# A change to a kernel

A Trainium2 kernel in raw Bass. Each change is traced through the code before it is run; then its result is given, and at the end why.

## The inputs

From the reference program:

~~~python
kernel_name = 'mk_flamingo_gated_d2_seqx_r4_0b75fa'
~~~

The reference program's inputs, by name, type and shape:

~~~text
x: float32 [2, 1024, 256]
ctx_1024: float32 [2, 77, 256]
mask_BxSxS2_bk1: bool [2, 1024, 77]
mask_BxS2_bk1: bool [2, 77]
g_xattn: float32 [2]
g_ffn: float32 [2]
L0_xattn_wq: float32 [16, 256, 64]
L0_xattn_bq: float32 [16, 64]
L0_xattn_wk: float32 [16, 256, 64]
L0_xattn_bk: float32 [16, 64]
L0_xattn_wv: float32 [16, 256, 64]
L0_xattn_bv: float32 [16, 64]
L0_xattn_wo: float32 [1024, 256]
L0_xattn_bo: float32 [256]
L0_ffn_cn_w1: float32 [256, 256]
L0_ffn_cn_b1: float32 [256]
L0_ffn_cn_w2: float32 [256, 128]
L0_ffn_cn_b2: float32 [128]
L0_ffn_cn_w3: float32 [128, 64]
L0_ffn_cn_b3: float32 [64]
L0_ffn_cn_w4: float32 [64, 1]
L0_ffn_cn_b4: float32 [1]
L0_ffn_gc_w1: float32 [256, 128]
L0_ffn_gc_b1: float32 [128]
L0_ffn_gc_w2: float32 [128, 64]
L0_ffn_gc_b2: float32 [64]
L0_ffn_gc_w3: float32 [64, 1]
L0_ffn_gc_b3: float32 [1]
L0_ffn_adaptive_range: float32 [1]
L1_xattn_Wq: float32 [256, 256]
L1_xattn_Wk: float32 [256, 256]
L1_xattn_Wv: float32 [256, 256]
L1_xattn_Wo: float32 [256, 256]
L1_ffn_w_router: float32 [256, 8]
L1_ffn_w1: float32 [8, 256, 512]
L1_ffn_w3: float32 [8, 256, 512]
L1_ffn_w2: float32 [8, 512, 256]
L1_ffn_ws1: float32 [256, 512]
L1_ffn_ws3: float32 [256, 512]
L1_ffn_ws2: float32 [512, 256]
~~~

## The kernel

This version passes the check below. Parts that the changes do not touch are left out, as marked.

~~~python
from contextlib import ExitStack
import concourse.bass as bass
from concourse import mybir
P = 128
B, S, D = 2, 1024, 256
T = B * S // P
TB = T // B
KD = D // P
NK = 77
H = 16
DK = 64
HD = D // H
PAIRS = H // 2
PW = 2 * NK
HK = H * NK
HALF = HK // 2
KC = (HK + P - 1) // P
LASTK = HK - (KC - 1) * P
# ... lines 19 to 26 stand in the diff
NG = B * S // G4
NE = 8
F = 512
FC = F // P
GROUPS = [0, 8, 4, 12]
SLOTS = 2 * B * S // P + NE - 1
# ... lines 33 to 39 stand in the diff
U32 = mybir.dt.uint32
ALU = mybir.AluOpType
ACT = mybir.ActivationFunctionType
AX = mybir.AxisListType
C_ID = 0
C_UP = C_ID + P
C_BD = C_UP + P
# ... lines 47 to 51 left out
C_TK = C_SG + 1
C_SP = C_TK + T
C_N = C_SP + 1
V_GX, V_GF, V_AR, V_GB3, V_CB4 = 0, 2, 4, 5, 6
V_CB1, V_CB2, V_CB3, V_GB1, V_GB2 = 7, 9, 10, 11, 12
V_BK, V_BV, V_BQ = 13, 21, 29
V_N = 37
def heads_of(c):
    last = min(c * P + P, HK) - 1
    return c * P // NK, last // NK - c * P // NK + 1
class Chain:
    def __init__(self, eng, sem):
        self.eng, self.sem, self.base, self.n = eng, sem, 0, 0
    def __call__(self, ins):
        ins.then_inc(self.sem, 1)
        self.n += 1
        self.eng.wait_ge(self.sem, self.base + self.n)
    def mark(self, ins):
        ins.then_inc(self.sem, 1)
        self.n += 1
    def sync(self):
        self.eng.wait_ge(self.sem, self.base + self.n)
    def enter(self, turn, each):
        self.at = self.n + (self.base if isinstance(self.base, int) else 0)
# ... lines 76 to 79 left out
def after(eng, sem, value):
    if not isinstance(value, int) or value > 0:
        eng.wait_ge(sem, value)
# ... lines 83 to 87 left out
def spread(ap, axis, shape):
    return ap.unsqueeze(axis).to_broadcast(shape)
def build(nc, x, ctxT, maskT, mask1, consts, small, wk0, wv0, wq0T, wo0, bo0, cw1, cw2, cw3, cw4,
          gw1, gw2, gw3, wq1, wk1, wv1, wo1, wr, w1, w3, w2, ws1, ws3, ws2, out, dbg=None):
    st = ExitStack()
    with st:
# ... lines 94 to 97 left out
        ps = st.enter_context(nc.psum_tensor("ps", [P, 8, 512], F32))
        xs = sb("x_rows", [T, D])
        con = sb("consts_sb", C_N)
        par = sb("params_sb", V_N)
        ctx = sb("ctx_sb", [KD, B * NK])
        early = sb("early", 2 * NE * KD * F)
        middle = sb("middle", NE * FC * D + T * RW)
        work = sb("work", 7392)
# ... lines 106 to 109 left out
        stats = sb("stats", [T, 6]); mv = sb("mean_var", [T, 2])
        vare = sb("var_eps", T); rstd = sb("rstd", T); mhalf = sb("minus_half", T)
        mx = sb("maxes", H); den = sb("den", H); rden = sb("rden", H)
        gate = sb("gates", 4); gw = sb("gate_work", 8)
        ones_bf = sb("ones_bf", P, BF16)
        up_bf = sb("upper_bf", P, BF16)
# ... lines 116 to 118 left out
        def cut(region, at, shape):
            n = 1
            for s in shape:
                n *= s
            v = region[:, at:at + n]
            if len(shape) == 1:
                return v
            names = "abcd"[:len(shape)]
            return v.rearrange(f"p ({' '.join(names)}) -> p {' '.join(names)}", **dict(zip(names[1:], shape[1:])))
# ... lines 128 to 139 stand in the diff
        h2 = [cut(early, 10240 + 512 * p, [G4]) for p in range(2)]
        h3 = [cut(early, 11264 + 512 * p, [G4]) for p in range(2)]
        tt = [cut(early, 12288 + 512 * p, [G4]) for p in range(2)]
        cs = cut(early, 13312, [G4]); u0 = cut(early, 13824, [G4]); u1 = cut(early, 14336, [G4])
        w2s = cut(middle, 0, [NE, FC, D])
        trow = cut(middle, NE * FC * D, [T, RW])
        xn4 = trow[:, :, 0:D]
        xn = [cut(work, 256 * p, [D]) for p in range(2)]
# ... lines 148 to 159 left out
        wsum = cut(masks, 1360, [PAIRS]); shift = cut(masks, 1376, [PAIRS])
# ... lines 161 to 195 left out
        spare = work[:, 7392 - RW:7392]
        slot_meta = sb("slot_tokens", [SLOTS, 2])
# ... lines 198 to 206 stand in the diff
        r_xn r_tx r_ev r_lg r_lgc r_e r_esc r_mask r_rank r_pos r_zero r_row r_scat0 r_scat1
        s_h s_sil s_hs s_y s_res e_ld0 e_ld1 e_tx e_xt e_h e_sil e_hh e_th e_hTa e_hTv e_y e_yc e_pick e_meta e_to e_turn e_add st_out""".split()
# ... lines 209 to 212 left out
            return n // 2 % 2 + 2 * (n % 2)
        block = st.enter_context(nc.Block())
# ... lines 215 to 228 stand in the diff
                             (fw2[:], cw2.rearrange("(k p) n -> p k n", p=P)), (fw3[:], cw3), (fw4[0:64], cw4), (fw4[64:P], cw4),
                             (cb3[0:64, :], small[0:64, V_CB3:V_CB3 + 2]), (cb3[64:P, :], small[0:64, V_CB3:V_CB3 + 2]),
# ... lines 231 to 239 stand in the diff
            sp.dma_start(out[T * P:(T + 1) * P, :], spare[:, 0:D]).then_inc(q["st_out"], 16)
            sp.wait_ge(q["n_pv"], T)
            for e in range(NE):
                sp.dma_start(w2s[:, e, :, :], w2[e].rearrange("(f p) d -> p f d", p=P)).then_inc(q["ld_w2"], 16)
            sp.wait_ge(q["f_bt"], T // 2)
            for e in range(NE):
                sp.dma_start(w13[:, e, 0, :, :], w1[e].rearrange("(k p) n -> p k n", p=P)).then_inc(q["ld_w13"], 16)
                sp.dma_start(w13[:, e, 1, :, :], w3[e].rearrange("(k p) n -> p k n", p=P)).then_inc(q["ld_w13"], 16)
            sp.wait_ge(q["a_sc"], 3 * T)
            sp.dma_start(sw13[:, 0, :, :], ws1.rearrange("(k p) n -> p k n", p=P)).then_inc(q["ld_sh"], 16)
            sp.dma_start(sw13[:, 1, :, :], ws3.rearrange("(k p) n -> p k n", p=P)).then_inc(q["ld_sh"], 16)
            sp.wait_ge(q["a_pv"], T)
            sp.dma_start(sw2, ws2.rearrange("(f p) d -> p f d", p=P)).then_inc(q["ld_sh2"], 16)
            def store(o):
                sp.wait_ge(q["s_res"], 2 * o + 2)
                t = GROUPS[o]
                sp.dma_start(out[t * P:(t + 4) * P, :].rearrange("(t p) d -> p t d", p=P),
                             xs[:, t:t + 4, :]).then_inc(q["st_out"], 16)
            for o in range(NG - 2):
                store(o)
            sp.wait_ge(q["r_scat0"], T * 16)
            sp.wait_ge(q["r_scat1"], T * 16)
            def load(i, k):
# ... lines 263 to 265 left out
                sp.dma_start(xg[k], rows_in[bass.ds(s * P, P), :]).then_inc(q[f"e_ld{k}"], 16)
# ... lines 267 to 270 left out
            with sp.Fori(1, SLOTS // 2) as i:
# ... lines 272 to 275 left out
        def _(pool):
            pool.dma_start(par[:], small).then_inc(q["ld_par"], 16)
# ... lines 278 to 284 stand in the diff
            pool.wait_ge(q["ld_mask"], 32)
            nc.gpsimd.tensor_scalar(mlhs[:], mask_u8[:], BIG, -BIG, ALU.mult, ALU.add).then_inc(q["mask_done"], 1)
            pool.wait_ge(q["pool_seq"], 1)
            for n, (a, z) in enumerate(NORMS):
                pool.wait_ge(q["var_done"], n + 1)
                nc.gpsimd.tensor_tensor(quarters(rstd[:])[:, :, a:z, :], quarters(vare[:])[:, :, a:z, :],
                                        quarters(mhalf[:])[:, :, a:z, :], ALU.pow).then_inc(q["rstd_done"], 1)
# ... lines 292 to 299 left out
            def accumulate(i, k):
# ... lines 301 to 304 left out
                nc.gpsimd.tensor_tensor(turn[:], mhalf[:, 0:1], mhalf[:, 0:1], ALU.mult).then_inc(q["e_turn"], 1)
                pool.indirect_dma_start(out[:, :], bass.IndirectOffsetOnAxis(ap=to[k][:, 0:1], axis=0),
                                        yo[k], None, compute_op=ALU.add).then_inc(q["e_add"], 16)
# ... lines 308 to 316 left out
        def _(pe):
            def mm(o, l, r, start=True, stop=True, **kw):
# ... lines 319 to 335 stand in the diff
                last = mm(ps[:, (6, 7, 0)[t // 6], NK * (t % 6):NK * (t % 6) + NK],
# ... lines 337 to 369 stand in the diff
                        last = mm(ps[:, 7, PW * m:PW * m + PW], (wk1s, wv1s)[w][:, k, P * m:P * m + P], ctx[:, k, :],
                                  k == 0, k == KD - 1)
                last.then_inc(q["su1_mm"], 1)
            def su1_turn(b):
                for c in range(KC):
                    n = KC * b + c
                    after(pe, q["su1_t"], n - 1)
                    for m in halves_of(c):
                        at = ZL + c * P - HALF * m
                        last = tr(ps[:, 2 + 4 * (n % 2), P * m:P * m + P], z1[:, b, m, at:at + P])
                    last.then_inc(q["su1_tm"], 1)
# ... lines 381 to 412 left out
            def pv0(i, k):
# ... lines 414 to 416 left out
                for c in range(KC):
                    if c % 4 == 0:
                        pe.wait_ge(q["n_pt"], 3 * t + c // 4 + 1)
                    last = mm(ps[:, 6 + p, 0:D], pt[p][:, c, :], vo[:, p, c, :], c == 0, c == KC - 1)
                last.then_inc(q["n_pv"], 1)
            def step0(i, k, prev=True, nxt=True):
                scores0(i, k, prev)
                if prev:
                    trans_p(i, k - 1, "n", "_p")
                if nxt:
# ... lines 427 to 436 stand in the diff
            with pe.Fori(2, TB - 1) as i:
                step0(i, 0)
                step0(i, 1)
            step0(TB - 1, 0)
            step0(TB - 1, 1, nxt=False)
            def to_columns(n, banks):
                g = ffn_group(n)
                pe.wait_ge(q["f_xn"], 4 * n + 4)
# ... lines 445 to 460 left out
            def net3(p):
# ... lines 462 to 464 left out
                mm(ps[64:P, 3, :], fw3[:], h2[1]).then_inc(q["f_l3"], 1)
            def net4(p):
                pe.wait_ge(q["f_a3"], p + 1)
                if p in (2, 3):
                    pe.wait_ge(q["su1_dve"], p - 1)
                for k in range(2):
                    rows = slice(64 * k, 64 * k + 64)
                    mm(ps[:, 7 - 4 * k, :], fw4[rows], h3[p % 2][rows, :]).then_inc(q["f_l4"], 1)
            def to_rows(n, u, bank):
                g = ffn_group(n)
                pe.wait_ge(q["f_upd"], 2 * NG + n + 5)
                for j in range(2):
                    for m in range(KD):
                        at = P * (2 * u + j)
# ... lines 479 to 485 left out
            pe.wait_ge(q["ld_ffn"], 176)
# ... lines 487 to 528 left out
            pe.wait_ge(q["su1_dve"], 2)
# ... lines 530 to 600 left out
            pe.wait_ge(q["mrow_done"], 1)
            pe.wait_ge(q["f_res"], 4)
            pe.wait_ge(q["su1_t"], B * KC)
# ... lines 604 to 646 left out
            def router_xt(o, bank):
                pe.wait_ge(q["r_xn"], 4 * o + 4)
# ... lines 649 to 652 left out
            def logits(o, bank):
                pe.wait_ge(q["r_ev"], 2 * o + 2)
                for j in range(4):
                    at = NE * (4 * (o % 2) + j)
# ... lines 657 to 680 left out
            def s_down(o, u):
                pe.wait_ge(q["s_hs"], 4 * o + 4)
                after(pe, q["s_res"], 2 * o + u - 1)
                for j in range(2):
                    for f in range(FC):
                        at = P * (2 * u + j)
# ... lines 687 to 689 left out
            pe.wait_ge(q["ld_sh"], 32)
# ... lines 691 to 709 left out
            pe.wait_ge(q["ld_sh2"], 16)
# ... lines 711 to 782 left out
            pe.wait_ge(q["ld_w13"], 32 * NE)
            pe.wait_ge(q["ld_w2"], 16 * NE)
# ... lines 785 to 798 left out
        def _(act):
            def copy(o, i):
                return nc.scalar.activation(o, i, ACT.Copy)
# ... lines 802 to 812 stand in the diff
                act.wait_ge(q["n_seed_mm"], n + 1)
# ... lines 814 to 830 stand in the diff
                    h0, nh = heads_of(c)
                    act.wait_ge(q["su1_tm"], n + 1)
                    for m in halves_of(c):
                        a, z = max(h0, 8 * m), min(h0 + nh, 8 * m + 8)
                        src = ps[:, 2 + 4 * (n % 2), P * m + HD * (a - 8 * m):P * m + HD * (z - 8 * m)]
                        last = copy(va[:, b, c, a - h0:z - h0, 0:HD], src.rearrange("p (h d) -> p h d", d=HD))
                    last.then_inc(q["su1_t"], 1)
            def ev_xt(i, k, pre, used):
# ... lines 839 to 847 left out
                else:
                    copy(o, ps[:, 5, 0:D]).then_inc(q["a_xt"], 1)
            def ev_pt(i, k, pre, groups=(0, 1, 2)):
                t = 2 * i + k
                after(act, q[pre + "_pv"], t - 1)
                for j in groups:
                    c0, c1 = PTG[j]
                    act.wait_ge(q[pre + "_tp"], 3 * t + j + 1)
                    bank = ps[:, 3 + (k + j) % 2, :]
# ... lines 857 to 862 left out
            def exps(i, k, pre, scale):
                t = 2 * i + k
                act.wait_ge(q[pre + "_sub"], 3 * t + 3)
                nc.scalar.activation(sc[k % 2], sc[k % 2], ACT.Exp, scale=scale).then_inc(q[pre + "_exp"], 1)
            def seeds0(i, k, units):
                t = 2 * i + k
                if units[0] == 0:
                    act.wait_ge(q["n_seeds"], 3)
# ... lines 871 to 873 left out
                for u in units:
                    a, z = UNITS[u]
                    act.wait_ge(q["n_sub"], 3 * t - 2 + u)
                    copy(ps[:, u, 0:NK * (z - a)].rearrange("p (h t) -> p h t", t=NK),
                         spread(pick[:, k % 2, :], 1, [P, z - a, NK])).then_inc(q["n_seed"], 1)
            def step0(i, k, prev=True, nxt=True):
                if prev:
                    ev_pt(i, k - 1, "n")
                if nxt:
                    ev_xt(i, k + 1, "n", "n_sc")
                    seeds0(i, k + 1, (0, 1))
                exps(i, k, "n", DK ** -0.5)
# ... lines 886 to 891 stand in the diff
            step0(1, 1)
            with act.Fori(2, TB - 1) as i:
                step0(i, 0)
                step0(i, 1)
            step0(TB - 1, 0)
            step0(TB - 1, 1, nxt=False)
# ... lines 898 to 904 left out
            def act1(n, o):
                act.wait_ge(q["f_l1"], 2 * n + o + 1)
                nc.scalar.activation(h1[n % 2][:, o, :], ps[:, 4 * (n % 2) + o, :], ACT.Gelu,
                                     bias=par[:, V_CB1 + o:V_CB1 + o + 1]).then_inc(q["f_a1"], 1)
            def act2(n):
                act.wait_ge(q["f_l2"], n + 1)
                nc.scalar.activation(h2[n % 2], ps[:, 4 * (n % 2) + 2, :], ACT.Gelu,
                                     bias=par[:, V_CB2:V_CB2 + 1]).then_inc(q["f_a2"], 1)
# ... lines 913 to 915 left out
            def act4(n):
# ... lines 917 to 919 left out
                nc.scalar.activation(tt[n % 2], ps[:, 7 - 4 * (n % 2), :], ACT.Tanh, bias=hb[:, 1:2],
                                     scale=0.5).then_inc(q["f_a4"], 1)
# ... lines 922 to 932 left out
            act.wait_ge(q["ld_ffn"], 176)
# ... lines 934 to 936 left out
            nc.scalar.activation(gh1[:], ps[:, 6, 0:B], ACT.Gelu, bias=par[:, V_GB1:V_GB1 + 1]).then_inc(q["f_gact"], 1)
            act1(2, 1)
            act.wait_ge(q["f_gmm"], 2)
            nc.scalar.activation(gh2[:], ps[0:64, 6, 0:B], ACT.Gelu,
                                 bias=par[0:64, V_GB2:V_GB2 + 1]).then_inc(q["f_gact"], 1)
# ... lines 942 to 945 left out
            nc.scalar.activation(gtan[:], ps[:, 6, 0:B], ACT.Tanh, bias=hb[:, 0:1], scale=0.5).then_inc(q["f_gact"], 1)
# ... lines 947 to 960 left out
            act.wait_ge(q["ones_done"], B)
# ... lines 962 to 965 left out
            def ev_at(i, k):
# ... lines 967 to 969 left out
                copy(attT.rearrange("p k t -> p (k t)"), ps[:, 7, 0:D]).then_inc(q["a_atT"], 1)
            def ev_q(i, k):
# ... lines 972 to 974 left out
                copy(qT[k % 2].rearrange("p k t -> p (k t)"), ps[:, 5, 0:D]).then_inc(q["a_q"], 1)
            def seeds(i, k):
                t = 2 * i + k
                for u, (a, z) in enumerate(UNITS):
                    act.wait_ge(q["a_sub"], 3 * t - 2 + u)
                    copy(ps[:, u, 0:NK * (z - a)].rearrange("p (h t) -> p h t", t=NK),
                         spread(seed[:, k % 2, :], 1, [P, z - a, NK])).then_inc(q["a_seed"], 1)
# ... lines 982 to 998 left out
            copy(seed.rearrange("p b t -> p (b t)"), ps[:, 4, 0:B * NK]).then_inc(q["seed_row"], 1)
# ... lines 1000 to 1013 left out
            def ev_router(o, bank):
                for m in range(KD):
                    act.wait_ge(q["r_tx"], 2 * o + m + 1)
                    copy(xT[o][:, m, :], ps[:, bank + m, :]).then_inc(q["r_ev"], 1)
# ... lines 1018 to 1037 left out
            def e_xt(i, k):
# ... lines 1039 to 1041 left out
                copy(xgT[k % 2].rearrange("p k t -> p (k t)"), ps[:, 4, 0:D]).then_inc(q["e_xt"], 1)
            def e_ht(i, k):
# ... lines 1044 to 1046 left out
                copy(hT[k % 2][:, 0:2, :].rearrange("p f t -> p (f t)"), ps[:, 5, 0:2 * P]).then_inc(q["e_hTa"], 1)
# ... lines 1048 to 1071 left out
        def _(dve):
            v = nc.vector
            seq = Chain(dve, q["dve_seq"])
            def norm_stats(tile):
                seq.mark(v.bn_stats(stats[:, tile, :], xs[:, tile, :]))
            def norm(o, tile):
                return v.tensor_scalar(o, xs[:, tile, :], mv[:, tile, 0:1], rstd[:, tile:tile + 1]
                                       if isinstance(tile, int) else rstd[:, bass.ds(tile, 1)],
                                       ALU.subtract, ALU.mult)
            def variances(n):
                a, z = NORMS[n]
                seq.sync()
                for b in range(B):
                    for t in range(TB * b + 2 * a, TB * b + 2 * z):
                        seq.mark(v.bn_aggr(mv[:, t, :], stats[:, t, :]))
# ... lines 1087 to 1136 stand in the diff
                for b in range(B):
                    for m in range(2):
                        o = kb1[:, b, m, :] if w == 0 else z1[:, b, m, ZL:ZL + HALF]
# ... lines 1140 to 1148 stand in the diff
                for u, (a, z) in enumerate(UNITS):
                    dve.wait_ge(q[pre + "_sc"], 3 * t + u + 1)
                    n = z - a
                    src = ps[:, u, 0:NK * n].rearrange("p (h t) -> p h t", h=n)
                    seq(v.tensor_reduce(mx[:, a:z], src, AX.X, ALU.max))
                    v.tensor_tensor(sc[k % 2][:, NK * a:NK * z].rearrange("p (h t) -> p h t", h=n), src,
                                    spread(mx[:, a:z], 2, [P, n, NK]), ALU.subtract).then_inc(q[pre + "_sub"], 1)
            def xn0(i, k, pre):
                t = 2 * i + k
                after(dve, q[pre + "_tx"], t - 1)
                norm(xn[k % 2], tile_of(i, k)).then_inc(q[pre + "_xn"], 1)
            def step0(i, k, prev=True, nxt=True):
                soft(i, k, "n")
                dve.wait_ge(q["n_exp"], 2 * i + k + 1)
                s3 = sc[k % 2].rearrange("p (h t) -> p h t", h=H)
                seq(v.tensor_reduce(den[:], s3, AX.X, ALU.add))
                seq(v.reciprocal(rden[:], den[:]))
                v.tensor_tensor(s3, s3, spread(rden[:], 2, [P, H, NK]), ALU.mult).then_inc(q["n_p"], 1)
                if prev:
                    res0(i, k - 1)
                if nxt:
                    xn0(i, k + 2, "n")
                if prev:
                    norm_stats(tile_of(i, k - 1))
            def res0(i, k):
                tile = tile_of(i, k)
                dve.wait_ge(q["n_pv"], 2 * i + k + 1)
# ... lines 1176 to 1186 stand in the diff
            seq(v.tensor_scalar(mval[:, 0:2], mval[:, 2:4], 0.0, None, ALU.mult))
            for b in range(B):
# ... lines 1189 to 1197 stand in the diff
                step0(i, 1)
            seq.leave(TB - 3)
            def normed(count, tiles, o, ready):
                dve.wait_ge(q["rstd_done"], count)
                for t in tiles:
# ... lines 1203 to 1215 stand in the diff
            dve.wait_ge(q["f_upd"], NG)
            cv = csum[:].rearrange("p m (b h) -> p m b h", h=2)
            seq(v.tensor_tensor(gcx[:], cv[:, :, :, 0], cv[:, :, :, 1], ALU.add))
            v.tensor_scalar(gcx[:], gcx[:], 1.0 / S, None, ALU.mult).then_inc(q["f_gcx"], 1)
            seq.mark(v.tensor_tensor(below[:], spread(con[:, C_RE:C_RE + NE], 1, [P, NE, NE]),
                                     spread(con[:, C_RE:C_RE + NE], 2, [P, NE, NE]), ALU.is_gt))
# ... lines 1222 to 1224 left out
            def update(n):
# ... lines 1226 to 1232 left out
                v.tensor_tensor(x1, x1, u1, ALU.subtract).then_inc(q["f_upd"], 1)
                dve.wait_ge(q["f_upd"], n + 5)
            def ffn_out(n, u, bank, turn):
# ... lines 1236 to 1238 left out
                v.scalar_tensor_tensor(xx, ps[:, bank, :], gate[:, 2:3], xx, ALU.mult,
                                       ALU.add).then_inc(q["f_res"], 1)
# ... lines 1241 to 1243 left out
            for n in range(10):
                update(n)
                if n == 3:
                    su1_build(0)
                    for a, z in ((0, ZL), (ZL + HALF, Z1)):
                        seq.mark(v.memset(z1[:, :, :, a:z], 0.0))
                if n == 5:
                    seq.sync()
# ... lines 1252 to 1260 stand in the diff
                o = ps[:, 6, 0:H * (HD + 1)].rearrange("p (h e) -> p h e", e=HD + 1)
                seq(v.reciprocal(rden[:], o[:, :, HD]))
                after(dve, q["a_at"], t)
                v.tensor_tensor(att.rearrange("p (h e) -> p h e", e=HD), o[:, :, 0:HD],
                                spread(rden[:], 2, [P, H, HD]), ALU.mult).then_inc(q["a_att"], 1)
            def res1(i, k):
                tile = tile_of(i, k)
                dve.wait_ge(q["a_wo"], 2 * i + k + 1)
                v.scalar_tensor_tensor(xs[:, tile, :], ps[:, 7, 0:D], gate[:, 1:2], xs[:, tile, :],
                                       ALU.mult, ALU.add).then_inc(q["a_res"], 1)
                dve.wait_ge(q["a_res"], 2 * i + k + 1)
            def step1(i, k, p1=True, p3=True, nxt=True):
# ... lines 1273 to 1277 left out
                if p3:
                    norm_stats(tile_of(i, k - 3))
                if nxt:
                    xn0(i, k + 2, "a")
# ... lines 1282 to 1291 stand in the diff
            step1(0, 1, p3=False)
            ffn_out(3, 0, 7, 7)
            step1(1, 0, p3=False)
            res1(1, -2)
            soft(1, 1, "a")
            ffn_out(3, 1, 7, 8)
# ... lines 1298 to 1307 stand in the diff
                step1(i, 1)
# ... lines 1309 to 1324 stand in the diff
                v.tensor_copy(lg4, ps[:, 5 + n, 0:8 * NE].rearrange("p (a t e) -> p a t e", a=2, e=NE)
                              ).then_inc(q["r_lgc"], 1)
                dve.wait_ge(q["r_lgc"], n + 1)
            def s_prod(o, f):
# ... lines 1329 to 1332 left out
                v.tensor_tensor(hs[o % 2][:, f, :], sil_s[n % 4], ps[:, 2 * (n % 3) + 1, :],
                                ALU.mult).then_inc(q["s_hs"], 1)
            def s_out(o, u):
# ... lines 1336 to 1338 left out
                v.scalar_tensor_tensor(xx, ps[:, 6 + u, :], gw[:, 0:1], xx, ALU.mult, ALU.add).then_inc(q["s_res"], 1)
# ... lines 1340 to 1371 left out
            def route_weights():
# ... lines 1373 to 1377 left out
                seq.mark(v.reciprocal(ersum[:], esum[:]))
                for k in range(2):
                    seq.mark(v.tensor_reduce(wt[k][:], (ra, lg2)[k][:], AX.X, ALU.add))
                seq.sync()
                seq.mark(v.scalar_tensor_tensor(trow[:, :, D + 1], wt[1][:], gw[:, 1:2], ersum[:], ALU.mult, ALU.mult))
                seq(v.tensor_tensor(wt[0][:], wt[0][:], wt[1][:], ALU.subtract))
# ... lines 1384 to 1390 stand in the diff
            s_prod(0, 1)
            s_prod(0, 2)
            logits_in(1)
            one_hot(oh[0], lg, m1)
            v.tensor_tensor(esc[:], lg[:], spread(m1[:], 2, full), ALU.subtract).then_inc(q["r_esc"], 1)
            seq.mark(v.tensor_scalar(trow[:, :, D + 3], r1[:], -1.0, float(NE + 1), ALU.mult, ALU.add))
# ... lines 1397 to 1400 left out
            v.tensor_tensor(msk[:], oh[0][:], oh[1][:], ALU.add).then_inc(q["r_mask"], 1)
# ... lines 1402 to 1424 left out
            def e_meta(i, k):
# ... lines 1426 to 1428 left out
                v.scalar_tensor_tensor(meta[:, 1:2], xg[k][:, D + 3:D + 4], sexp[:, bass.ds(s, 1)],
                                       xg[k][:, D + 2:D + 3], ALU.is_equal, ALU.mult).then_inc(q["e_pick"], 1)
                v.tensor_copy(meta[:, 0:1], xg[k][:, D:D + 1])
                dve.wait_ge(q["e_pick"], s + 1)
                v.tensor_tensor(meta[:, 1:2], meta[:, 1:2], xg[k][:, D + 1:D + 2], ALU.add).then_inc(q["e_meta"], 1)
# ... lines 1434 to 1439 left out
            def e_hh(i, k):
# ... lines 1441 to 1444 left out
                v.tensor_tensor(hh[k % 2], sil[k % 2], ps[:, 2 * (k % 2) + 1, :], ALU.mult).then_inc(q["e_hh"], 1)
            def e_y(i, k):
# ... lines 1447 to 1452 left out
                v.tensor_scalar(yo[k % 2], ps[:, 7, 0:D], meta[:, 1:2], None, ALU.mult).then_inc(q["e_yc"], 1)
# ... lines 1454 to 1471 left out
def kernel(**inputs):
# ... lines 1473 to 1476 left out
    con = np.zeros((P, C_N), np.float32)
# ... lines 1478 to 1501 left out
    for col, name in ((V_BK, "L0_xattn_bk"), (V_BV, "L0_xattn_bv"), (V_BQ, "L0_xattn_bq")):
# ... lines 1503 to 1531 left out
~~~

## The check

Each version is built for the chip and then run in the instruction-level simulator with its race detector on. The run must end, and the outputs must be finite and agree with the reference within bounds. A version can fail by a data race, a semaphore race, a deadlock, NaN or inf, wrong values, a read of memory that it has not written, or a refusal by the build. The simulator fills memory that was never written with NaN and refuses most reads of bytes that still belong to an earlier tile.

## Change 1, to the kernel above

~~~diff
--- before.py
+++ after.py
@@ -19,8 +19,6 @@
 BO_ROW = 96
 UNITS = [(0, 6), (6, 12), (12, 16)]
 PTG = [(0, 4), (4, 8), (8, KC)]
-ZS = PW + P
-ZN = PAIRS * ZS + P
 ZL = 104
 Z1 = ZL + HALF + 48
 G4 = 512
@@ -33,7 +31,7 @@
 RW = D + 4
 EPS = 1e-5
 BIG = 1e30
-NORMS = [(0, 4), (0, 2), (2, 4), (0, 1), (1, 2), (2, 4), (0, 2), (2, 4)]
+NORMS = [(0, 1), (1, 2), (2, 4), (0, 2), (2, 4), (0, 1), (1, 2), (2, 4), (0, 2), (2, 4)]
 F32 = mybir.dt.float32
 BF16 = mybir.dt.bfloat16
 I32 = mybir.dt.int32
@@ -128,12 +126,17 @@
         ident = con[:, C_ID:C_ID + P]
         wk_s = cut(early, 0, [KD, H * DK]); wv_s = cut(early, 2048, [KD, H * DK])
         wq_s = cut(early, 4096, [PAIRS, D]); wo_s = cut(early, 6144, [PAIRS, D])
-        kbd = cut(early, 8192, [B, PAIRS, PW])
-        zv = cut(early, 8192 + B * PAIRS * PW, [B, ZN])
+        ks = cut(early, 8192, [PAIRS, PW]); vs = cut(early, 8192 + PAIRS * PW, [PAIRS, PW])
+        warm = cut(work, 0, [2 * P])
         z1 = cut(work, 1536, [B, 2, Z1])
         w13 = cut(early, 0, [NE, 2, KD, F])
         gk = cut(middle, 0, [B, KD, HK])
         vo = cut(middle, B * KD * HK, [B, KC, D])
+        def score_weights(m, r, j0, j1):
+            return gk.rearrange("p b k (j r t) -> p k r j b t", r=2, t=NK)[:, m, r, j0:j1, :, :]
+        def value_rows(h):
+            at = 512 * h if h < 8 else 8192 + 2 * PAIRS * PW + 512 * (h - 8)
+            return early[0:NK, at:at + 512]
         st_x = cut(early, 0, [KD, NG, G4])
         xng = cut(early, 4096, [NG, 4, D])
         h1 = [cut(early, 8192 + 1024 * p, [2, G4]) for p in range(2)]
@@ -198,9 +201,9 @@
         turn = sb("turn", 1)
         to = [sb(f"out_index{k}", 1, U32) for k in range(2)]
         rows_in = nc.dram_tensor("expert_rows", (SLOTS * P, RW), F32, kind="Internal").ap()
-        names = """ld_x ld_par ld_con pool_fill ld_ctx ld_k0 ld_k1 ld_q ld_v ld_o ld_mask ld_bo ld_ffn ld_l1 ld_w13 ld_w2 ld_sh ld_sh2
+        names = """ld_x0 ld_x ld_par ld_con vo_fill ld_ctx ld_k0 ld_k1 ld_k2 ld_q ld_q2 ld_v ld_o ld_mask ld_bo ld_vo warm_done ld_ffn ld_l1 ld_w13 ld_w2 ld_sh ld_sh2
         dve_seq act_seq pool_seq var_done rstd_done memset_done gate_done
-        su_mm su_kv su_wsum su_shift su_w su_g_mm su_g su_v_mm su_v bo_done ones_done su1_mm su1_dve su1_tm su1_t mask_done mrow_done
+        su_mm su_kv su_wsum su_shift su_w su_w2 su_pa su_pb su_ea su_ed bo_done ones_done su1_mm su1_dve su1_tm su1_t mask_done mrow_done
         seed_mm seed_row n_seed_mm n_seeds n_pick n_seed n_xn n_tx n_xt n_sc n_sub n_exp n_p n_tp n_pt n_pv n_res
         f_xn f_tx f_ev f_gcx f_gmm f_gact f_cpl f_l1 f_l2 f_l3 f_l4 f_a1 f_a2 f_a3 f_a4 f_upd f_bt f_res
         a_seed a_xn a_tx a_xt a_qm a_q a_sc a_sub a_exp a_tp a_pt a_pv a_att a_at a_atT a_wo a_res
@@ -215,14 +218,26 @@
         @block.sync
         def _(sp):
             sp.dma_start(ctx[:], ctxT).then_inc(q["ld_ctx"], 16)
-            for a, z in ((0, 3 * P), (3 * P, H * DK)):
-                sp.dma_start(wk_s[:, :, a:z], wk0[:, a:z].rearrange("(k p) n -> p k n", p=P)).then_inc(q[f"ld_k{a // 384}"], 16)
+            for n, (a, z) in enumerate(((0, P), (P, 4 * P), (4 * P, H * DK))):
+                sp.dma_start(wk_s[:, :, a:z], wk0[:, a:z].rearrange("(k p) n -> p k n", p=P)).then_inc(q[f"ld_k{n}"], 16)
             sp.dma_start(wv_s, wv0.rearrange("(k p) n -> p k n", p=P)).then_inc(q["ld_v"], 16)
-            sp.dma_start(wq_s, wq0T.rearrange("(j p) n -> p j n", p=P)).then_inc(q["ld_q"], 16)
+            wq_rows = wq0T.rearrange("(j p) n -> p j n", p=P)
+            sp.dma_start(wq_s[:, 0:4, :], wq_rows[:, 0:4, :]).then_inc(q["ld_q"], 16)
+            sp.dma_start(wq_s[:, 4:8, :], wq_rows[:, 4:8, :]).then_inc(q["ld_q2"], 16)
             sp.dma_start(wo_s, wo0.rearrange("(j p) n -> p j n", p=P)).then_inc(q["ld_o"], 16)
-            for n in range(4):
+            for n, name in ((0, "ld_x0"), (2, "ld_x0"), (1, "ld_x"), (3, "ld_x")):
                 sp.dma_start(xs[:, 4 * n:4 * n + 4, :],
-                             x[512 * n:512 * n + 512, :].rearrange("(t p) d -> p t d", p=P)).then_inc(q["ld_x"], 16)
+                             x[512 * n:512 * n + 512, :].rearrange("(t p) d -> p t d", p=P)).then_inc(q[name], 16)
+            sp.wait_ge(q["vo_fill"], 1)
+            for b in range(B):
+                sp.dma_start(vo[BO_ROW:BO_ROW + 1, b, KC - 1, :], bo0).then_inc(q["ld_bo"], 16)
+            for h in range(H):
+                sp.wait_ge(q["su_ed" if h % 2 else "su_ea"], 7 + h // 2)
+                for c in range(NK * h // P, (NK * h + NK - 1) // P + 1):
+                    a, z = max(NK * h, P * c), min(NK * h + NK, P * c + P)
+                    sp.dma_start(vo[a - P * c:z - P * c, :, c, :],
+                                 value_rows(h)[a - NK * h:z - NK * h, :].rearrange("p (b d) -> p b d", b=B)
+                                 ).then_inc(q["ld_vo"], 16)
             for dst, src in ((wk1s, wk1), (wv1s, wv1), (wq1s, wq1), (wo1s, wo1)):
                 sp.dma_start(dst, src.rearrange("(k p) n -> p k n", p=P)).then_inc(q["ld_l1"], 16)
             for dst, src in ((fw1[:], cw1.rearrange("(k p) n -> p k n", p=P)),
@@ -231,9 +246,6 @@
                              (gwt1[:], gw1.rearrange("(k p) n -> p k n", p=P)), (gwt2[:], gw2), (gwt3[:], gw3),
                              (wrs[:], wr.rearrange("(k p) n -> p k n", p=P))):
                 sp.dma_start(dst, src).then_inc(q["ld_ffn"], 16)
-            sp.wait_ge(q["su_v"], B * KC // 2)
-            for b in range(B):
-                sp.dma_start(vo[BO_ROW:BO_ROW + 1, b, KC - 1, :], bo0).then_inc(q["ld_bo"], 16)
             sp.wait_ge(q["memset_done"], 1)
             for s in range(SLOTS):
                 sp.dma_start(rows_in[s * P:(s + 1) * P, :], spare).then_inc(q["r_zero"], 16)
@@ -278,7 +290,6 @@
             pool.dma_start(con[:], consts).then_inc(q["ld_con"], 16)
             pool.dma_start(mask_u8[:], maskT).then_inc(q["ld_mask"], 16)
             pool.dma_start(mrow_u8[:], mask1).then_inc(q["ld_mask"], 16)
-            nc.gpsimd.memset(zv.rearrange("p b n -> p (b n)"), 0.0).then_inc(q["pool_fill"], 1)
             nc.gpsimd.memset(mhalf[:], -0.5).then_inc(q["pool_seq"], 1)
             pool.wait_ge(q["ld_con"], 16)
             nc.gpsimd.tensor_copy(id_bf, ident[0:NK, 0:NK]).then_inc(q["mask_done"], 1)
@@ -319,17 +330,20 @@
                 return nc.tensor.matmul(o, l, r, start=start, stop=stop, **kw)
             def tr(o, i, rows=P):
                 return nc.tensor.transpose(o, i, ident[0:rows, 0:rows])
+            pe.wait_ge(q["warm_done"], 1)
+            for n in range(4):
+                mm(ps[:, 7, 0:2 * P], warm[:, 0:P], warm)
             pe.wait_ge(q["ld_ctx"], 16)
-            pe.wait_ge(q["ld_k0"], 16)
             for w, ws in enumerate((wk_s, wv_s)):
-                for u in range(3):
-                    if u == 1 - w:
-                        pe.wait_ge(q["ld_v" if w else "ld_k1"], 16)
-                    for j in range(3 * u, min(3 * u + 3, PAIRS)):
-                        o = ps[:, 3 * w + u, PW * (j - 3 * u):PW * (j - 3 * u) + PW]
-                        for k in range(KD):
-                            last = mm(o, ws[:, k, P * j:P * j + P], ctx[:, k, :], k == 0, k == KD - 1)
-                    last.then_inc(q["su_mm"], 1)
+                for j in range(PAIRS):
+                    u = j // 3
+                    if j in ((0, 1, 4), (0,))[w]:
+                        pe.wait_ge(q["ld_v" if w else f"ld_k{(j + 2) // 3}"], 16)
+                    o = ps[:, 3 * w + u, PW * (j - 3 * u):PW * (j - 3 * u) + PW]
+                    for k in range(KD):
+                        last = mm(o, ws[:, k, P * j:P * j + P], ctx[:, k, :], k == 0, k == KD - 1)
+                    if j % 3 == 2 or j == PAIRS - 1:
+                        last.then_inc(q["su_mm"], 1)
             pe.wait_ge(q["mask_done"], 2)
             pe.wait_ge(q["su_kv"], 1)
             for t in range(T):
@@ -337,33 +351,40 @@
                           mlhs[:, t // TB, P * (t % TB):P * (t % TB) + P], id_bf)
                 if t % 6 == 5 or t == T - 1:
                     last.then_inc(q["n_seed_mm"], 1)
-            pe.wait_ge(q["su_kv"], 6)
-            for n in range(6 * B):
-                b, m, u = n // 6, n // 3 % 2, n % 3
-                after(pe, q["su_g"], n - 4)
-                if n < 3:
-                    pe.wait_ge(q["su_w"], min(3 * n + 3, PAIRS))
-                for j in range(3 * u, min(3 * u + 3, PAIRS)):
-                    o = ps[:, 1 + n % 5, PW * (j - 3 * u):PW * (j - 3 * u) + PW]
-                    last = mm(o, wq_s[:, j, P * m:P * m + P], kbd[:, b, j, :])
-                last.then_inc(q["su_g_mm"], 1)
-            pe.wait_ge(q["su_g"], 6 * B)
+            def banks_of(n):
+                after(pe, q["su_ea"], n - 3)
+                after(pe, q["su_ed"], n - 3)
+                return (2 * n + 1) % 8, (2 * n + 2) % 8
+            pe.wait_ge(q["su_kv"], 3)
+            for n in range(6):
+                u, m = n // 2, n % 2
+                j0, j1 = 3 * u, min(3 * u + 3, PAIRS)
+                if n in (1, 2):
+                    pe.wait_ge(q["su_kv"], 4 + n)
+                if n in (2, 3):
+                    pe.wait_ge(q["n_seeds"], 2 * n - 3)
+                if m == 0:
+                    pe.wait_ge(q["su_w"], min(j1, 4))
+                    after(pe, q["su_w2"], j1 - 4)
+                banks = banks_of(n)
+                for j in range(j0, j1):
+                    for r in range(2):
+                        rows = slice(64 * r, 64 * r + 64)
+                        last = mm(ps[:, banks[r], PW * (j - j0):PW * (j - j0) + PW], wq_s[rows, j, P * m:P * m + P],
+                                  ks[rows, j, :])
+                        if j == j1 - 1:
+                            last.then_inc(q[("su_pa", "su_pb")[r]], 1)
             pe.wait_ge(q["ld_o"], 16)
-            pe.wait_ge(q["n_seeds"], 2)
-            for b in range(B):
-                for n in range(KC // 2):
-                    m = b * (KC // 2) + n
-                    after(pe, q["su_v"], m - 2)
-                    for c in (2 * n, 2 * n + 1):
-                        js = range(c * P // PW, (min(c * P + P, HK) - 1) // PW + 1)
-                        for j in js:
-                            at = P + ZS * j + c * P - PW * j
-                            last = mm(ps[:, 5 + m % 3, D * (c % 2):D * (c % 2) + D], zv[:, b, at:at + P],
-                                      wo_s[:, j, :], j == js[0], j == js[-1])
-                    last.then_inc(q["su_v_mm"], 1)
-            pe.wait_ge(q["n_seeds"], 3)
-            pe.wait_ge(q["ld_con"], 16)
+            def value_out(j):
+                banks = banks_of(6 + j)
+                for b in range(B):
+                    for r in range(2):
+                        rows = slice(64 * r, 64 * r + 64)
+                        last = mm(ps[0:NK, banks[r], D * b:D * b + D], vs[rows, j, NK * b:NK * b + NK], wo_s[rows, j, :])
+                        if b == B - 1:
+                            last.then_inc(q[("su_pa", "su_pb")[r]], 1)
             def su1(w):
+                pe.wait_ge(q["ld_l1"], 64)
                 pe.wait_ge(q["f_a4"], 2 * w + 3)
                 for m in range(2):
                     for k in range(KD):
@@ -427,10 +448,19 @@
                     xt(i, k + 1, "n")
                 if prev:
                     pv0(i, k - 1)
-            pe.wait_ge(q["su_v"], B * KC // 2)
+            pe.wait_ge(q["ld_con"], 16)
+            for j in range(PAIRS - 1):
+                value_out(j)
+            pe.wait_ge(q["su_ea"], 11)
             xt(0, 0, "n")
+            value_out(PAIRS - 1)
+            for name in ("su_ea", "su_ed"):
+                pe.wait_ge(q[name], 13)
             step0(0, 0, prev=False)
+            for name in ("su_ea", "su_ed"):
+                pe.wait_ge(q[name], 14)
             pe.wait_ge(q["bo_done"], 1)
+            pe.wait_ge(q["ld_vo"], 16 * (H + KC - 1))
             step0(0, 1)
             step0(1, 0)
             step0(1, 1)
@@ -802,11 +832,11 @@
             act.wait_ge(q["ld_par"], 16)
             nc.scalar.activation(gate[:], par[:, V_GX:V_GX + 4], ACT.Tanh).then_inc(q["gate_done"], 1)
             act.wait_ge(q["ld_q"], 16)
-            for j in range(PAIRS):
+            for j in range(4):
                 last = nc.scalar.activation(cut(middle, D * j, [D]), wq_s[:, j, :], ACT.Copy, accum_out=wsum[:, j:j + 1])
             last.then_inc(q["su_wsum"], 1)
             act.wait_ge(q["su_shift"], 1)
-            for j in range(PAIRS):
+            for j in range(4):
                 nc.scalar.activation(wq_s[:, j, :], wq_s[:, j, :], ACT.Identity,
                                      bias=shift[:, j:j + 1]).then_inc(q["su_w"], 1)
             for n in range(3):
@@ -814,17 +844,21 @@
                 t0, t1 = 6 * n, min(6 * n + 6, T)
                 copy(seed0[:, t0:t1, :].rearrange("p t k -> p (t k)"),
                      ps[:, (6, 7, 0)[n], 0:NK * (t1 - t0)]).then_inc(q["n_seeds"], 1)
-            for n in range(12):
-                b, m, u = n // 6, n // 3 % 2, n % 3
-                a, z = UNITS[u]
-                act.wait_ge(q["su_g_mm"], n + 1)
-                copy(gk[:, b, m, NK * a:NK * z], ps[:, 1 + n % 5, 0:NK * (z - a)]).then_inc(q["su_g"], 1)
+            def even_rows(n):
+                act.wait_ge(q["su_pa"], n + 1)
+                bank = ps[:, (2 * n + 1) % 8, :]
+                if n < 6:
+                    j0, j1 = 3 * (n // 2), min(3 * (n // 2) + 3, PAIRS)
+                    ins = copy(score_weights(n % 2, 0, j0, j1),
+                               bank[:, 0:PW * (j1 - j0)].rearrange("p (j b t) -> p j b t", b=B, t=NK))
+                else:
+                    ins = nc.scalar.activation(value_rows(2 * (n - 6)), bank[0:NK, :], ACT.Copy, scale=gate[0:NK, 0:1])
+                ins.then_inc(q["su_ea"], 1)
+            for n in range(6):
+                even_rows(n)
             act.wait_ge(q["gate_done"], 1)
-            for n in range(B * KC // 2):
-                b, c = n // (KC // 2), 2 * (n % (KC // 2))
-                act.wait_ge(q["su_v_mm"], n + 1)
-                nc.scalar.activation(vo[:, b, c:c + 2, :].rearrange("p c d -> p (c d)"), ps[:, 5 + n % 3, :],
-                                     ACT.Copy, scale=gate[:, 0:1]).then_inc(q["su_v"], 1)
+            for n in range(6, 13):
+                even_rows(n)
             def su1_turned(b):
                 for c in range(KC):
                     n = KC * b + c
@@ -886,6 +920,7 @@
                 if nxt:
                     seeds0(i, k + 1, (2,))
             ev_xt(0, 0, "n", "n_sc")
+            even_rows(13)
             step0(0, 0, prev=False)
             step0(0, 1)
             step0(1, 0)
@@ -1087,50 +1122,73 @@
                 seq.sync()
                 v.tensor_scalar(quarters(vare[:])[:, :, a:z, :], quarters(mv[:, :, 1])[:, :, a:z, :], EPS, None,
                                 ALU.add).then_inc(q["var_done"], 1)
-            seq(v.memset(kbd.rearrange("p b j n -> p (b j n)"), 0.0))
-            dve.wait_ge(q["ld_par"], 16)
-            for w, col in enumerate((V_BK, V_BV)):
-                if w == 1:
-                    dve.wait_ge(q["pool_fill"], 1)
-                for u in range(3):
-                    j0, j1 = 3 * u, min(3 * u + 3, PAIRS)
-                    dve.wait_ge(q["su_mm"], 3 * w + u + 1)
-                    for r in range(2):
-                        rows = slice(64 * r, 64 * r + 64)
-                        src = ps[rows, 3 * w + u, 0:PW * (j1 - j0)].rearrange("p (j b t) -> p j b t", b=B, t=NK)
-                        for b in range(B):
-                            if w == 0:
-                                o = kbd[rows, b, j0:j1, NK * r:NK * r + NK]
-                            else:
-                                o = zv[rows, b, P:P + PAIRS * ZS].rearrange("p (j s) -> p j s", s=ZS)[
-                                    :, j0:j1, NK * r:NK * r + NK]
-                            last = v.tensor_tensor(o, src[:, :, b, :],
-                                                   spread(par[rows, col + j0:col + j1], 2, [64, j1 - j0, NK]), ALU.add)
-                    last.then_inc(q["su_kv"], 1)
-            dve.wait_ge(q["su_wsum"], 1)
-            seq(v.tensor_tensor(shift[:], par[:, V_BQ:V_BQ + PAIRS], wsum[:], ALU.subtract))
-            v.tensor_scalar(shift[:], shift[:], 1.0 / D, None, ALU.mult).then_inc(q["su_shift"], 1)
-            dve.wait_ge(q["ld_con"], 16)
-            seq(v.memset(spare, 0.0))
-            v.tensor_copy(spare[:, D:D + 1], con[:, C_SP:C_SP + 1]).then_inc(q["memset_done"], 1)
+            v.memset(warm, 0.0).then_inc(q["warm_done"], 1)
+            v.memset(vo[64:P, :, KC - 1, :], 0.0).then_inc(q["vo_fill"], 1)
+            seq.mark(v.memset(spare, 0.0))
             seq.mark(v.memset(ones_bf[:], 1.0))
+            seq.mark(v.memset(den[:], 0.0))
             for p in range(2):
                 seq.mark(v.memset(pt[p][:, KC - 1, :], 0.0))
             seq.sync()
             for p in range(2):
                 seq.mark(v.memset(pt[p][BO_ROW:BO_ROW + 1, KC - 1, :], 1.0))
-            seq.mark(v.tensor_copy(up_bf[:], con[:, C_UP:C_UP + P]))
+            dve.wait_ge(q["ld_par"], 16)
             seq.mark(v.tensor_scalar(hb[:, 0:1], par[:, V_GB3:V_GB3 + 1], 0.5, None, ALU.mult))
             seq.mark(v.tensor_scalar(hb[:, 1:2], par[:, V_CB4:V_CB4 + 1], 0.5, None, ALU.mult))
+            def keys_values(w, u):
+                j0, j1 = 3 * u, min(3 * u + 3, PAIRS)
+                col, o = ((V_BK, ks), (V_BV, vs))[w]
+                dve.wait_ge(q["su_mm"], 3 * w + u + 1)
+                v.tensor_tensor(o[:, j0:j1, :], ps[:, 3 * w + u, 0:PW * (j1 - j0)].rearrange("p (j n) -> p j n", n=PW),
+                                spread(par[:, col + j0:col + j1], 2, [P, j1 - j0, PW]), ALU.add).then_inc(q["su_kv"], 1)
+            def shifts(j0):
+                seq(v.tensor_tensor(shift[:, j0:j0 + 4], par[:, V_BQ + j0:V_BQ + j0 + 4], wsum[:, j0:j0 + 4], ALU.subtract))
+                return v.tensor_scalar(shift[:, j0:j0 + 4], shift[:, j0:j0 + 4], 1.0 / D, None, ALU.mult)
+            for u in range(3):
+                keys_values(0, u)
+            dve.wait_ge(q["ld_con"], 16)
+            v.tensor_copy(spare[:, D:D + 1], con[:, C_SP:C_SP + 1]).then_inc(q["memset_done"], 1)
+            seq.mark(v.tensor_copy(up_bf[:], con[:, C_UP:C_UP + P]))
             for b in range(B):
                 v.tensor_copy(va[:, b, :, :, HD],
                               con[:, C_IN:C_IN + 3 * KC].rearrange("p (c h) -> p c h", h=3)).then_inc(q["ones_done"], 1)
-            seq(v.memset(den[:], 0.0))
-            dve.wait_ge(q["ld_x"], 64)
-            for t in range(T):
-                seq.mark(v.bn_stats(stats[:, t, :], xs[:, t, :]))
-            seq.sync()
+            keys_values(1, 0)
+            dve.wait_ge(q["ld_q2"], 16)
+            seq(v.tensor_reduce(wsum[:, 4:8], wq_s[:, 4:8, :], AX.X, ALU.add))
+            seq(shifts(4))
+            keys_values(1, 1)
+            dve.wait_ge(q["su_wsum"], 1)
+            shifts(0).then_inc(q["su_shift"], 1)
+            keys_values(1, 2)
+            for j in range(4, PAIRS):
+                v.tensor_scalar(wq_s[:, j, :], wq_s[:, j, :], shift[:, j:j + 1], None, ALU.add).then_inc(q["su_w2"], 1)
+            def odd_rows(n):
+                dve.wait_ge(q["su_pb"], n + 1)
+                bank = ps[:, (2 * n + 2) % 8, :]
+                if n < 6:
+                    j0, j1 = 3 * (n // 2), min(3 * (n // 2) + 3, PAIRS)
+                    ins = v.tensor_copy(score_weights(n % 2, 1, j0, j1),
+                                        bank[:, 0:PW * (j1 - j0)].rearrange("p (j b t) -> p j b t", b=B, t=NK))
+                else:
+                    ins = v.tensor_scalar(value_rows(2 * (n - 6) + 1), bank[0:NK, :], gate[0:NK, 0:1], None, ALU.mult)
+                ins.then_inc(q["su_ed"], 1)
+            def x_stats(a, z, name):
+                dve.wait_ge(q[name], 32)
+                for b in range(B):
+                    for t in range(TB * b + a, TB * b + z):
+                        norm_stats(t)
+            for n in range(6):
+                odd_rows(n)
+            x_stats(0, 2, "ld_x0")
             variances(0)
+            dve.wait_ge(q["gate_done"], 1)
+            for n in range(6, 10):
+                odd_rows(n)
+            dve.wait_ge(q["rstd_done"], 1)
+            norm(xn[0], 0).then_inc(q["n_xn"], 1)
+            norm(xn[1], TB).then_inc(q["n_xn"], 1)
+            for n in range(10, 14):
+                odd_rows(n)
             def su1_build(w):
                 dve.wait_ge(q["su1_mm"], w + 1)
                 src = ps[:, 7, 0:2 * PW].rearrange("p (m b t) -> p m b t", m=2, b=B)
@@ -1140,9 +1198,6 @@
                         last = v.tensor_tensor(o.rearrange("p (h t) -> p h t", h=8), spread(src[:, m, b, :], 1, [P, 8, NK]),
                                                spread(con[:, C_BD:C_BD + 8], 2, [P, 8, NK]), ALU.mult)
                 last.then_inc(q["su1_dve"], 1)
-            dve.wait_ge(q["rstd_done"], 1)
-            norm(xn[0], 0).then_inc(q["n_xn"], 1)
-            norm(xn[1], TB).then_inc(q["n_xn"], 1)
             def soft(i, k, pre):
                 t = 2 * i + k
                 after(dve, q[pre + "_tp"], 3 * t - 3)
@@ -1176,11 +1231,19 @@
                 ins = v.tensor_tensor(xs[:, tile, :], xs[:, tile, :], ps[:, 6 + k % 2, 0:D], ALU.add)
                 ins.then_inc(q["n_res"], 1)
                 dve.wait_ge(q["n_res"], 2 * i + k + 1)
-            dve.wait_ge(q["gate_done"], 1)
             dve.wait_ge(q["ld_bo"], 16 * B)
             v.tensor_scalar(vo[BO_ROW:BO_ROW + 1, :, KC - 1, :], vo[BO_ROW:BO_ROW + 1, :, KC - 1, :],
                             gate[BO_ROW:BO_ROW + 1, 0:1], None, ALU.mult).then_inc(q["bo_done"], 1)
             step0(0, 0, prev=False)
+            x_stats(2, 4, "ld_x0")
+            variances(1)
+            step0(0, 1)
+            x_stats(4, 8, "ld_x")
+            variances(2)
+            dve.wait_ge(q["rstd_done"], 2)
+            step0(1, 0)
+            step0(1, 1)
+            dve.wait_ge(q["rstd_done"], 3)
             seq(v.tensor_scalar(mrf[:], mrow_u8[:], BIG, -BIG, ALU.mult, ALU.add))
             seq(v.tensor_reduce(mval[:, 0:2], mrow_u8[:], AX.X, ALU.add))
             seq(v.reciprocal(mval[:, 2:4], mval[:, 0:2]))
@@ -1189,9 +1252,6 @@
                 seq.mark(v.tensor_scalar(mrow[b], mrf[:, b, :], mval[:, b:b + 1], None, ALU.add))
             seq.sync()
             v.memset(den[:], 0.0).then_inc(q["mrow_done"], 1)
-            step0(0, 1)
-            step0(1, 0)
-            step0(1, 1)
             with dve.Fori(2, TB - 1) as i:
                 seq.enter(i - 2, 12)
                 step0(i, 0)
@@ -1203,13 +1263,13 @@
                     norm(o(t), t).then_inc(q[ready], 1)
             pair_tiles = [[4 * ffn_group(n) + j for n in (2 * p, 2 * p + 1) for j in range(4)] for p in range(2)]
             step0(TB - 1, 0, nxt=False)
-            variances(1)
-            normed(2, pair_tiles[0], lambda t: xng[:, t // 4, t % 4, :], "f_xn")
+            variances(3)
+            normed(4, pair_tiles[0], lambda t: xng[:, t // 4, t % 4, :], "f_xn")
             step0(TB - 1, 1, nxt=False)
             res0(TB - 1, 1)
             norm_stats(T - 1)
-            variances(2)
-            normed(3, pair_tiles[1], lambda t: xng[:, t // 4, t % 4, :], "f_xn")
+            variances(4)
+            normed(5, pair_tiles[1], lambda t: xng[:, t // 4, t % 4, :], "f_xn")
             sgn = con[:, C_SG:C_SG + 1]
             seq(v.tensor_scalar(cpl[:, 3:4], par[:, V_AR:V_AR + 1], 0.7, None, ALU.mult))
             seq.mark(v.tensor_scalar(cpl[:, 0:1], par[:, V_AR:V_AR + 1], 0.3, sgn, ALU.mult, ALU.mult))
@@ -1252,9 +1312,9 @@
                     su1_build(1)
             ffn_out(0, 0, 0, 1)
             ffn_out(1, 0, 4, 2)
-            variances(3)
+            variances(5)
             ffn_out(1, 1, 5, 3)
-            dve.wait_ge(q["rstd_done"], 4)
+            dve.wait_ge(q["rstd_done"], 6)
             def att1(i, k):
                 t = 2 * i + k
                 dve.wait_ge(q["a_pv"], t + 1)
@@ -1282,10 +1342,10 @@
             xn0(0, 0, "a")
             xn0(0, 1, "a")
             ffn_out(0, 1, 1, 4)
-            variances(4)
+            variances(6)
             update(10)
             step1(0, 0, p1=False, p3=False)
-            dve.wait_ge(q["rstd_done"], 5)
+            dve.wait_ge(q["rstd_done"], 7)
             ffn_out(2, 0, 7, 5)
             ffn_out(2, 1, 6, 6)
             update(11)
@@ -1298,10 +1358,10 @@
             att1(1, 0)
             norm_stats(tile_of(1, -2))
             xn0(1, 3, "a")
-            variances(5)
+            variances(7)
             step1(2, 0)
             step1(2, 1)
-            dve.wait_ge(q["rstd_done"], 6)
+            dve.wait_ge(q["rstd_done"], 8)
             with dve.Fori(3, TB - 1) as i:
                 seq.enter(i - 3, 10)
                 step1(i, 0)
@@ -1309,16 +1369,16 @@
             seq.leave(TB - 4)
             tiles_of = [[t + j for t in GROUPS[2 * n:2 * n + 2] for j in range(4)] for n in range(2)]
             step1(TB - 1, 0, nxt=False)
-            variances(6)
+            variances(8)
             step1(TB - 1, 1, nxt=False)
             res1(TB - 1, -1)
             norm_stats(tile_of(TB - 1, -1))
-            normed(7, tiles_of[0], lambda t: xn4[:, t, :], "r_xn")
+            normed(9, tiles_of[0], lambda t: xn4[:, t, :], "r_xn")
             att1(TB - 1, 1)
             for k in range(2):
                 res1(TB - 1, k)
                 norm_stats(tile_of(TB - 1, k))
-            variances(7)
+            variances(9)
             def logits_in(n):
                 dve.wait_ge(q["r_lg"], 2 * n + 2)
                 lg4 = lg[:].rearrange("p (a b t) e -> p a b t e", a=2, b=2)[:, :, n, :, :]
@@ -1384,7 +1444,7 @@
                 v.scalar_tensor_tensor(trow[:, :, D + 2], wt[0][:], gw[:, 1:2], ersum[:], ALU.mult,
                                        ALU.mult).then_inc(q["r_row"], 1)
             logits_in(0)
-            normed(8, tiles_of[1], lambda t: xn4[:, t, :], "r_xn")
+            normed(10, tiles_of[1], lambda t: xn4[:, t, :], "r_xn")
             s_prod(0, 0)
             seq.mark(v.tensor_scalar(gw[:, 0:1], gate[:, 3:4], 1.0 / 3.0, None, ALU.mult))
             seq(v.tensor_scalar(gw[:, 1:2], gate[:, 3:4], 2.0 / 3.0, None, ALU.mult))
~~~

### Trace

1. Hunks in order.
- ZS/ZN are dropped and NORMS grows from 8 to 10 entries.
- `kbd`/`zv` become `ks`, `vs`, `warm`, `score_weights` and `value_rows`.
- The semaphore list gains ld_x0, ld_k2, ld_q2, ld_vo, vo_fill, warm_done, su_w2, su_pa/pb/ea/ed and loses pool_fill, su_g*, su_v*.
- SP splits loads, moves bo0 earlier and copies value rows into `vo`; ld_l1 and ld_ffn go behind that. Pool loses the `zv` memset.
- PE gains warm matmuls, per-half K=64 matmuls over all eight banks, and `value_out`; `su1` gains an ld_l1 wait.
- ACT does half the `wq` shift and `even_rows`. DVE does the other half, `odd_rows`, split statistics, moved memsets, moved mask-row code and renumbered variances.

2. Space in `early` (16384 words). wk 0–2048, wv to 4096, wq to 6144, wo to 8192, ks to 9424, vs to 10656. `value_rows(h)` takes 0–4096 for h<8 and 10656–14752 for h≥8, so it fits. Do rows h<8 overwrite live wk/wv? They are written at n≥6 after `su_pa`/`su_pb`, which PE increments behind all key/value matmuls, and matmuls complete in program order by the Trainium skill's TensorE page. They are dead by then.

3. Key/value loads. Column chunks are 0:128, 128:512 and 512:1024. PE waits at j=0, 1, 4 on `ld_k{(j+2)//3}` = k0, k1, k2, covering j=0, 1–3, 4–7. `warm` is memset by DVE before `warm_done`; it shares words with `xn[0]`, but `norm(xn[0], 0)` comes after DVE waited `su_mm`, behind the warm matmuls. Bank 7's warm result is never read.

4. PSUM banks at the first trips. The banks are (2n+1)%8 and (2n+2)%8.
- n=0: 1,2 need key evacuation; `su_kv`≥3 covers them.
- n=1: 3,4 need `su_kv`≥5 (values u=0,1).
- n=2: 5,6 need `su_kv`≥6 and seed bank 6, `n_seeds`≥1.
- n=3: 7,0 need `n_seeds`≥3.
- n=4: 1,2 again, waiting `su_ea`, `su_ed`≥1, which is n=0 evacuated.

Every later n waits for n-3 on both counts, exactly the evacuation of n-4. Half r=0 always lands in odd banks and r=1 in even ones, so the row tiles do not share a bank concurrently, and ACT and DVE read different banks.

5. Query weights. ACT shifts j=0..3 (su_w); DVE reduces and shifts j=4..7 after `ld_q2`. At n=0 PE waits su_w≥3; n=2 waits su_w≥4 and su_w2≥2 (j=4,5); n=4 waits su_w2≥4. DVE's chain waits after the reduction and after `shifts(4)`, so `shift[:, 4:8]` is complete before use. ACT's columns come through `su_shift`. ACT's scratch in `middle` 0–1024 overlaps gk, but DVE waited `su_wsum` before any gk write.

6. Index meaning. PE writes PW*(j-j0) with (b t) inside; `score_weights` views head = 2j+r and yields [p, j, b, t], the same order. `value_out` writes b at D*b of [77, 512]; even rows go to head 2(n-6), odd to 2(n-6)+1. The DMA splits (b d) into `vo[:, :, c, :]`. Replacing block-diagonal zeros by 64-row halves gives the same products. The engines' operands are one PSUM input each, fp32, and legal partition starts.

7. DMA count into `vo`. HK=1232, KC=10; no interior multiple of 128 is a multiple of 77 below 9856, so the pieces are 16+9=25. PE waits 16*(H+KC-1)=400, exactly the total. Is h's source ready? h=0 waits `su_ea`≥7 (n=6 done); h=15 waits `su_ed`≥14. The last chunk's rows 64–127 are zeroed first: SP waits `vo_fill` before bo0 and all head copies. Row 96 is scaled by DVE after `ld_bo` 32; copied rows stop at 79.

8. Possible deadlock around the last value pair. PE runs n=6..12, waits `su_ea`≥11 (bank 5 of n=10), then needs `n_xn`. DVE does odd n=6..9, then waits `rstd_done` 1 and norms. PE at n=12 needs only 9 evacuations, so DVE's pause at 10 does not block it. n=13 needs 10 on each. ACT runs evens to 12, `ev_xt(0,0)`, then even 13; PE issues xt before value_out(7), matching. Pool's rstd depends on var_done and mask inputs only. No cycle appears.

9. Handover to attention. Scores use banks 0–2, last filled at n=12 and n=11; PE waits 13 on both counts. Transposes use 3 and 4 (n=13: 27%8=3, 28%8=4), after the 14 waits preceding `step0(0, 1)`. PV banks 6 and 7 were released at counts 11 and 12. Complete gk follows from the count of 13.

10. Statistics. ld_x0 carries x blocks 0 and 2 (tiles 0–3, 8–11), both needed for 32; ld_x carries the others. x_stats(0,2) covers tiles 0,1,8,9 = NORMS[0]. `xn0(0,2)` and `xn0(0,3)` use tiles 1 and 9, covered. step0(1,0) needs tile 2, after `rstd_done` 2. The loop at i=3 needs tile 4, after `rstd_done` 3. Old indices 1..7 all moved by 2 (3..9), waits 2..8 to 4..10; NORMS entries 3..9 equal old 1..7.

11. Moved DVE lines. `spare`, pt and den memsets are marked and `seq.sync()` precedes the dependent writes. The mask-row block before the loop still sits after rstd_done, hence after Pool's `ld_mask` wait; its PE reader waits `mrow_done`. Where `pt`, `masks`, `va` and the layer-1 weights lie is in left-out lines. Do delayed ld_l1 loads starve a reader? `su1` now waits 64; SP's preceding waits end at `su_ea`/`su_ed` 14, which need nothing loaded later. `value_rows` areas reused by st_x and h2 follow PE's ld_vo wait. Semaphores grow by about six; the printed list is near 141, under the 256 on the core, of which some are reserved.

12. Weighing: no fault was found on the printed lines. The riskiest access is PE's read of `vo` assembled by 25 DMAs over a memset, closed by `pe.wait_ge(q["ld_vo"], 16 * (H + KC - 1))` with `vo_fill` and `bo_done`; next is bank reuse, closed by `banks_of`. The unseen layout of `pt` and `masks` is what remains. A pass is forecast.

Verdict before the run: it passes the check (chance of passing: 84 in 100).

### Result

The version passed the check. It also gave the right result on a Trainium2 chip.

## Why change 1 passed

A near version failed with a data race:

~~~text
RaceCondition: Serialization hazard (Pool instruction with Q7 core 0 writing SBUF partitions 64-79 then Pool instruction with Q7 core 4 writing SBUF partitions 64-79): the earlier instruction is Pool instruction #10 and engine Pool is only synchronized with Pool instructions through #4 when the current instruction issues; two Q7 cores both reading, or both writing, the same 16 SBUF partitions at the same time can corrupt data and hang the Pool engine (seen on trn2 hardware). Make the Pool engine wait for the earlier instruction's completion before it issues the current one.
Earlier instruction:
[cut]
~~~

From that version to this one:

~~~diff
--- before.py
+++ after.py
@@ -202,5 +202,5 @@
         to = [sb(f"out_index{k}", 1, U32) for k in range(2)]
         rows_in = nc.dram_tensor("expert_rows", (SLOTS * P, RW), F32, kind="Internal").ap()
-        names = """ld_x0 ld_x ld_par ld_con pool_fill ld_ctx ld_k0 ld_k1 ld_k2 ld_q ld_q2 ld_v ld_o ld_mask ld_bo ld_vo warm_done ld_ffn ld_l1 ld_w13 ld_w2 ld_sh ld_sh2
+        names = """ld_x0 ld_x ld_par ld_con vo_fill ld_ctx ld_k0 ld_k1 ld_k2 ld_q ld_q2 ld_v ld_o ld_mask ld_bo ld_vo warm_done ld_ffn ld_l1 ld_w13 ld_w2 ld_sh ld_sh2
         dve_seq act_seq pool_seq var_done rstd_done memset_done gate_done
         su_mm su_kv su_wsum su_shift su_w su_w2 su_pa su_pb su_ea su_ed bo_done ones_done su1_mm su1_dve su1_tm su1_t mask_done mrow_done
@@ -229,5 +229,5 @@
                 sp.dma_start(xs[:, 4 * n:4 * n + 4, :],
                              x[512 * n:512 * n + 512, :].rearrange("(t p) d -> p t d", p=P)).then_inc(q[name], 16)
-            sp.wait_ge(q["pool_fill"], B)
+            sp.wait_ge(q["vo_fill"], 1)
             for b in range(B):
                 sp.dma_start(vo[BO_ROW:BO_ROW + 1, b, KC - 1, :], bo0).then_inc(q["ld_bo"], 16)
@@ -291,6 +291,4 @@
             pool.dma_start(mask_u8[:], maskT).then_inc(q["ld_mask"], 16)
             pool.dma_start(mrow_u8[:], mask1).then_inc(q["ld_mask"], 16)
-            for b in range(B):
-                nc.gpsimd.memset(vo[64:P, b, KC - 1, :], 0.0).then_inc(q["pool_fill"], 1)
             nc.gpsimd.memset(mhalf[:], -0.5).then_inc(q["pool_seq"], 1)
             pool.wait_ge(q["ld_con"], 16)
@@ -454,4 +452,5 @@
             for j in range(PAIRS - 1):
                 value_out(j)
+            pe.wait_ge(q["su_ea"], 11)
             xt(0, 0, "n")
             value_out(PAIRS - 1)
@@ -1125,4 +1124,5 @@
                                 ALU.add).then_inc(q["var_done"], 1)
             v.memset(warm, 0.0).then_inc(q["warm_done"], 1)
+            v.memset(vo[64:P, :, KC - 1, :], 0.0).then_inc(q["vo_fill"], 1)
             seq.mark(v.memset(spare, 0.0))
             seq.mark(v.memset(ones_bf[:], 1.0))
~~~

In this version Pool's first compute instruction is `nc.gpsimd.memset(mhalf[:], -0.5)`, which starts at partition 0. The zero fill runs on DVE as `v.memset(vo[64:P, :, KC - 1, :], 0.0).then_inc(q["vo_fill"], 1)`, and `sp.wait_ge(q["vo_fill"], 1)` holds back the `bo0` load and the head copies.

The near version filled `vo[64:P, b, KC - 1, :]` with two Pool memsets just before the `mhalf` memset. Cores count from an operand's start partition, so core 0 wrote partitions 64-79 there and core 4 writes them for `mhalf`. That is the pair of cores in the message. The pair of instructions is likely a `vo` memset (#10) and the `mhalf` memset. The two `vo` memsets share one core map, so they do not meet the rule against each other.

No Pool wait stood between: `then_inc(q["pool_fill"], 1)` was awaited by SP alone. The rule is the message's. The Trainium skill's GPSIMD page agrees that consecutive Pool instructions are no barrier between cores.

The original kernel's Pool memset of `zv` covered all partitions from 0, so its map matched that of `mhalf`.

The trace in hindsight. The forecast was right. Step 7 came nearest: it closed the fill's ordering against SP's copies with `vo_fill`, but never gave the engine or Pool's core map as a reason.

Step 8 is false: "Pool's rstd depends on var_done and mask inputs only". Pool also stands behind `pool.wait_ge(q["ld_con"], 16)` and `pool_seq`; neither closes a cycle. Step 11 is false: "near 141"; the printed names come to 137.

The other counts recompute, such as 25 DMAs and 400. Steps 8 to 10 lean on left-out bodies (`xt`, `scores0`, `tile_of`). The pass settles, for this checker, step 11's doubts about the unseen layouts and the later ld_l1 loads; the chip's right result is a separate observation.

To carry over. When a fill is put on Pool or taken off it, compare the start partitions of neighbouring Pool instructions that touch the same partitions. If they differ, different Q7 cores serve those partitions, and where both instructions read or both write them, Pool itself must have a wait for the earlier instruction or an explicit drain.
